# A change to a kernel

A Trainium2 kernel in raw Bass. Each change is traced through the code before it is run; then its result is given, and at the end why.

## The inputs

The reference program's inputs, by name, type and shape:

~~~text
x: float32 [625, 768]
src: int32 [10000]
dst: int32 [10000]
edge_type_4: int32 [10000]
L0_gnn_W1: float32 [4, 768, 768]
L0_gnn_root1: float32 [768, 768]
L0_gnn_b1: float32 [768]
L0_gnn_W2: float32 [4, 768, 768]
L0_gnn_root2: float32 [768, 768]
L0_gnn_b2: float32 [768]
L0_gnn_W3: float32 [4, 768, 768]
L0_gnn_root3: float32 [768, 768]
L0_gnn_b3: float32 [768]
L1_gnn_W1: float32 [768, 768]
L1_gnn_b1: float32 [768]
L1_gnn_W2: float32 [768, 768]
L1_gnn_b2: float32 [768]
L2_gnn_W1: float32 [768, 1024]
L2_gnn_a_src1: float32 [4, 256]
L2_gnn_a_dst1: float32 [4, 256]
L2_gnn_b1: float32 [1024]
L2_gnn_g1: float32 [1024]
L2_gnn_be1: float32 [1024]
L2_gnn_Wr1: float32 [768, 1024]
L2_gnn_br1: float32 [1024]
L2_gnn_W2: float32 [1024, 768]
L2_gnn_a_src2: float32 [1, 768]
L2_gnn_a_dst2: float32 [1, 768]
L2_gnn_b2: float32 [768]
L2_gnn_g2: float32 [768]
L2_gnn_be2: float32 [768]
L2_gnn_Wr2: float32 [1024, 768]
L2_gnn_br2: float32 [768]
L3_gnn_W1: float32 [768, 768]
L3_gnn_a_src1: float32 [8, 96]
L3_gnn_a_dst1: float32 [8, 96]
L3_gnn_b1: float32 [768]
L3_gnn_W2: float32 [768, 768]
L3_gnn_a_src2: float32 [1, 768]
L3_gnn_a_dst2: float32 [1, 768]
L3_gnn_b2: float32 [768]
~~~

## The kernel

This version passes the check below. Parts that the changes do not touch are left out, as marked.

~~~python
from contextlib import ExitStack
import concourse.bass as bass
from concourse import mybir
F32 = mybir.dt.float32
F32R = mybir.dt.float32r
BF16 = mybir.dt.bfloat16
FP16 = mybir.dt.float16
I32 = mybir.dt.int32
I16 = mybir.dt.int16
ALU = mybir.AluOpType
ACT = mybir.ActivationFunctionType
AX = mybir.AxisListType
# ... lines 13 to 16 left out
NB = N // BP
# ... lines 18 to 36 left out
HEADS3, C3 = 8, 96
# ... lines 38 to 56 left out
WPITCH = HW + 2 * HEADS3
# ... lines 58 to 65 left out
class Attention:
    def __init__(self, before, heads, c, k, pieces, residual, chunk, loops, events, kept):
        g = before
        self.index = g.index + 1 if g else 0
        self.heads, self.c, self.k, self.pieces, self.residual, self.chunk = heads, c, k, pieces, residual, chunk
        self.loops = loops
        self.w = c + 1
        self.by_head = not residual and heads > 1
        if self.by_head:
# ... lines 75 to 79 left out
        elif residual:
            self.units = [(h * self.w, self.w) for h, b in self.tiles]
        else:
            self.units = [(h * self.w, self.w) for h in range(heads)]
        self.gemm0 = g.gemm0 + len(g.banks) if g else 0
        self.head0 = g.head0 + g.heads if g else 0
        self.tile0 = g.tile0 + len(g.tiles) if g else 0
        self.unit0 = g.unit0 + len(g.units) if g else 0
        n = len(pieces)
        if residual:
            first = list(range(NB)) if g is None else [2, 0, 1, 3, 4]
            self.banks = first * n + [4 if i % 2 and (i < 10 or heads == 1) else 3 for i in range(NB * n)]
        else:
            self.banks = ([1, 2, 0, 3, 4] if heads > 1 else [0, 2, 3, 4, 1]) + [b % 8 for b in range(NB, NB * n)]
        self.end = chunk + (2 if residual else 1) * n * k
        self.events, self.kept_after = events, kept
        self.row_bank = 5 if residual else 2
        self.turn_banks = [5, 6, 7] if residual else [4, 5, 6, 7]
        self.parts = []
        for j in range(len(self.tiles)):
            for c in range(NB):
                if c == 0 or (j * NB + c) % 4 == 0:
                    self.parts.append([(j * NB + c) // 4, j, c, c + 1])
                else:
                    self.parts[-1][3] = c + 1
        self.turns = self.parts[-1][0] + 1
        self.part0 = g.part0 + len(g.parts) if g else 0
        self.turn0 = g.turn0 + g.turns if g else 0
        self.out_banks = 2 if self.by_head else 3 if residual else 4
        self.p_ring, self.g_ring = 4, 2
        self.source0 = (0 if g.index == 0 else g.source0 + len(g.tiles)) if g else 0
    def free_count(self, i):
        last = [j for j in range(i) if self.banks[j] == self.banks[i]]
        return self.gemm0 + last[-1] + 1 if last else 0
    def parts_of_tile(self, j):
        return self.part0 + max(i for i, p in enumerate(self.parts) if p[1] == j) + 1
    def parts_of_turn(self, v):
        return self.part0 + max(i for i, p in enumerate(self.parts) if p[0] == v) + 1
    def blocks_of_turn(self, v):
        return self.tile0 * NB + min(4 * (v + 1), len(self.tiles) * NB)
    def turns_within(self, tiles):
        return self.turns if tiles == len(self.tiles) else tiles * NB // 4
    def pair_bank(self, h):
        return 5 if self.residual else 4 if self.by_head else 2
    def out_bank(self, u):
# ... lines 125 to 131 stand in the diff
Q1 = Attention(Q0, 1, D, K8, PIECES, True, BASE_L2B, True, LONG_EVENTS, {})
Q2 = Attention(Q1, HEADS3, C3, KC, PIECES, False, BASE_L3, False, HEAD_EVENTS, {})
Q3 = Attention(Q2, 1, D, KC, PIECES, False, BASE_L3 + 2 * KC, False, PAIR_EVENTS, {})
LAYERS = (Q0, Q1, Q2, Q3)
A_ROWS = (("L2_gnn_a_src1", "L2_gnn_a_dst1"), ("L2_gnn_a_src2", "L2_gnn_a_dst2"),
          ("L3_gnn_a_src1", "L3_gnn_a_dst1"), ("L3_gnn_a_src2", "L3_gnn_a_dst2"))
PRE_RING = 4
def score_chunks():
    return [(i, p, k) for i, q in enumerate(LAYERS) for p in range(len(q.pieces)) for k in range(q.k)]
def score_slots():
    halves = [(1, 0, i) for i in range(H_UNITS)] + [(1, 1, i) for i in range(2 * NB, H_UNITS)]
    halves += [(2, 0, i) for i in range(1, H_UNITS)]
    chunks, table = list(range(len(PRE))), {}
    for at in halves:
        if chunks:
            n = 2 if PRE[chunks[0]][0] in (1, 3) else 1
            table[at], chunks = chunks[:n], chunks[n:]
    assert not chunks
    return table
PRE = score_chunks()
PRE_SLOTS = score_slots()
class Memory:
    def __init__(self, nc):
        base = (nc.sbuf_base + 63) // 64 * 64
        def at(name, shape, dt, offset):
            return nc.alloc_sbuf_tensor_at(name, shape, dt, offset=base + offset)
        self.ident = at("ident", [128, 128], F32, 0)
        self.ones = at("ones", [128, 16], F32, 512)
        small = 576
        wh = 1536
        wl = wh + WRING * WPITCH * 4
        raw = wl + WRING * WPITCH * 4
        x = raw + RAW * HW * 4
        xn = x + 30144
        ah = xn + D * NB * 4
        al = ah + 50112
        ci = al + 50176
        h = ci + 6272
        bias = h + 6208
        tail = bias + 9216
        assert base + tail + 4096 <= nc.sbuf_usable_end
        self.wh_pads = at("w_hi", [128, WRING, WPITCH], F32R, wh)
        self.wl_pads = at("w_lo", [128, WRING, WPITCH], F32R, wl)
        self.wh, self.wl = self.wh_pads[:, :, 0:HW], self.wl_pads[:, :, 0:HW]
        self.raw = at("w_raw", [128, RAW, HW], F32, raw)
# ... lines 177 to 239 left out
        self.before = at("strictly_before", [128, BP], BF16, tail + 3072)
# ... lines 241 to 267 left out
        self.al_neg2 = at("al_src_slope_negative", [128, NB, HEADS3], F32, bias + 5056)
# ... lines 269 to 280 left out
        self.elu = at("elu_exp", [128, 2, NB, C3], F32, ah + 56416 + 8 * 4 * N)
# ... lines 282 to 291 left out
        self.al = at("al", [128, NB, 2 * HEADS3], F32, ah + 99008)
        (self.al_src2, self.al_max) = (at(n, [128, NB, HEADS3], F32, ah + 99008 + 320 + 160 * i) for i, n in enumerate(
            ("al_src_slope", "al_max")))
        self.row12 = at("row_steep_flat", [128, 2, NB, HEADS3], F32, bias + 8832)
        self.al_parts = at("al_parts", [128, NB * 2 * HEADS3], F32R, bias + 8832)
        self.row_sel = at("row_select", [128, HEADS3], F32R, bias + 9152)
        self.al_sum = at("al_sum", [128, NB, HEADS3], F32, ah + 99008 + 640)
        self.row1, self.row2 = self.row12[:, 0, :, :], self.row12[:, 1, :, :]
        self.al_steep = at("al_src_steep", [128, NB, HEADS3], F32, ah + 56416 + 23840)
# ... lines 301 to 315 left out
def program(nc, x, src, dst, etype, weights, rgcn_bias, gcn_bias, vec, out):
    ctx = ExitStack()
    with ctx:
        nc.disable_value_cache = True
        mem = Memory(nc)
# ... lines 321 to 532 left out
        def source_tile(q, h, k):
            i = h % 2 * NB + k
            return mem.more[0:BP, i, :] if q.by_head and i < 6 else mem.tiles[0:BP, i - 5 if q.by_head else 1 + k, :]
        def scored(q, h, k):
            return q.source0 + h * NB + k + 1
        def made_by_vector(q, h, k):
            return scored(q, h, k) - LATE * (h if q is Q2 else HEADS3 if q is Q3 else 0)
        def made_late(h, k):
            return LATE * h + k - (NB - LATE) + 1
        def apart(q, h):
            return q.by_head and h > 0
# ... lines 544 to 556 left out
        def half_bias(piece):
            return mem.par[1][0:BP, piece * HW:piece * HW + HW].rearrange("p (h c) -> p h c", c=C3)
# ... lines 559 to 568 left out
        LAST = HEADS3 - 1
        LATE = 3
# ... lines 571 to 574 left out
        def feat(q, m, h0=0, h1=None):
            v = mem.feat[0:BP, 0:NB * q.heads * q.w].rearrange("p (m h w) -> p m h w", m=NB, h=q.heads)
            return v[:, m, h0:q.heads if h1 is None else h1, 0:q.c]
# ... lines 578 to 580 left out
        def features_of(q, piece):
            a, width = piece
# ... lines 583 to 645 left out
        def _(pool):
# ... lines 647 to 660 left out
            nc.gpsimd.memset(mem.ones[:, :], 1.0)
# ... lines 662 to 762 left out
            split_to(Q0.chunk + 26)
            pool.wait_ge(params_loaded, 16 * 3)
            for i in range(NB * len(Q0.pieces)):
                if i == 10:
                    q0_gain(0)
                elif i == 13:
                    q0_gain(1)
                q0_residual(i)
                if i == 4:
                    split_to(Q0.chunk + 31)
                elif i == 8:
# ... lines 774 to 790 left out
            split_to(Q1.chunk + 24)
# ... lines 792 to 811 left out
            for i, t in enumerate(late_counts):
                nc.gpsimd.tensor_copy(t, mem.ctot[0:BP, NB - LATE + i, 0:N]).then_inc(rows_added, 1)
            pool.wait_ge(rows_added, 1 + NB + LATE)
            def late_product(h, i):
                t = source_tile(Q2, h, NB - LATE + i)
                pool.wait_ge(tile_exp, scored(Q2, h, NB - LATE + i))
                nc.gpsimd.tensor_tensor(t, t, late_counts[i], ALU.mult).then_inc(late_ready, 1)
            def feature_bias(piece, m):
                pool.wait_ge(gemm_read, Q2.gemm0 + piece * NB + m + 1)
                f = feat(Q2, m, piece * (HEADS3 // 2), (piece + 1) * (HEADS3 // 2))
                nc.gpsimd.tensor_tensor(f, f, half_bias(piece), ALU.add).then_inc(feat_biased, 1)
            def unit_sum(h):
                e, t = mem.elu[0:BP, h % 2, :, :], strip(h)
# ... lines 825 to 832 left out
            for h in range(HEADS3):
                for i in range(LATE):
# ... lines 835 to 846 left out
        def _(act):
# ... lines 848 to 881 left out
            def h_hi(i, m, u, scale=None):
                act.wait_ge(h_done, i + 1)
                p, slot = span(m), i % 2
                if scale is None:
# ... lines 886 to 926 left out
            for step in plan:
# ... lines 928 to 931 left out
                elif step[0] == "tile" and step[1] == 0 and step[2] in ACT_SOURCES:
                    sources(ACT_SOURCES[step[2]])
                elif step[0] == "copy":
                    copy_sources(*step[1:])
                elif step[0] == "root":
# ... lines 937 to 939 left out
                    if last_sweep is not None:
# ... lines 941 to 943 left out
                elif step[0] == "sweep":
# ... lines 945 to 957 left out
            for i in range(H_LAYER):
# ... lines 959 to 965 left out
                elif i < 4 + (NREL - 1) * NB:
# ... lines 967 to 974 left out
            def load_chunk(c):
# ... lines 976 to 989 left out
                act.dma_start(mem.pre_raw[:, c % PRE_RING, :],
                              weights[q.chunk + p * q.k + k:q.chunk + p * q.k + k + 1, :, :].rearrange("a p n -> p (a n)")
# ... lines 992 to 1044 left out
                    for p in range(UNITS):
                        turn_hi_g(p)
            def load_row(name, row, width):
                act.dma_start(row[0:BP, 0:width],
                              vec[name].rearrange("(a n) -> a n", a=1).to_broadcast([BP, width])
                              ).then_inc(params_loaded, 16)
            chunks_split = [ACT_SPLITS]
            def split_hi(end):
                for c in range(chunks_split[0], min(end, NCHUNKS)):
                    act.wait_ge(raw_loaded[c % RAW], 16 * (c // RAW + 1))
                    act.wait_ge(w_used, c - WRING + 1)
                    nc.scalar.activation(mem.wh[:, c % WRING, :], mem.raw[:, c % RAW, :], ACT.Copy
                                         ).then_inc(w_hi_ready, 1)
                chunks_split[0] = max(chunks_split[0], min(end, NCHUNKS))
            def keep_row(h):
                act.wait_ge(row_sent, h + 1)
                a = row_col(Q0)
                nc.scalar.activation(kept_row(h), ps[0:BP, a:a + N], ACT.Copy, scale=1.0 - SLOPE).then_inc(row_kept, 1)
            def keep_flat(q, h):
                if apart(q, h):
                    act.wait_ge(flat_sent, h)
                else:
                    act.wait_ge(pair_sent, q.head0 + h - HEADS2 + 1)
                nc.scalar.activation(blocks(flat_row(h)), pair_row(q, h, 1)[:, :, 0:BP], ACT.Copy).then_inc(flat_kept, 1)
            def source_exp(q, h, k):
                t = source_tile(q, h, k)
                act.wait_ge(tile_scored, scored(q, h, k))
                nc.scalar.activation(t, t, ACT.Exp, bias=mem.al_src2[0:BP, k, h:h + 1]).then_inc(tile_exp, 1)
            def source_below(h, k):
                t = source_tile(Q2, h, k)
                act.wait_ge(tile_scored, scored(Q2, h, k))
                nc.scalar.activation(t, t, ACT.Relu, bias=mem.al_neg2[0:BP, k, h:h + 1], scale=-1.0).then_inc(below_zero, 1)
            def source_exp_below(h, k):
                t = source_tile(Q2, h, k)
                act.wait_ge(below_zero, made_late(h, k))
                nc.scalar.activation(t, t, ACT.Exp, scale=-1.0).then_inc(tile_exp, 1)
            exps_made = {q.index: 0 for q in LAYERS}
            def exps(q, tiles):
                for v in range(exps_made[q.index], q.turns_within(tiles)):
                    act.wait_ge(g_turned, q.blocks_of_turn(v))
                    last = min(4 * v + 4, len(q.tiles) * NB)
                    for n in range(4 * v, last):
                        h, b = q.tiles[n // NB]
                        t = turned_part(q, v, n, n + 1)
# ... lines 1089 to 1100 stand in the diff
                    if g < NB:
                        ins = nc.scalar.activation(mem.al[0:BP, m, 0:2 * q.heads], bank(bank_, HW, HW + 2 * q.heads), ACT.Copy)
                        if g == NB - 1:
                            ins.then_inc(al_ready, 1)
                        elif q is Q2:
                            ins.then_inc(al_read, 1)
                    a, width = q.pieces[piece % n]
                    b = bank(bank_, 0, width)
                    if q is Q2 and g < NB - 1:
                        continue
                    if q is Q2 and g == NB - 1:
                        act.wait_ge(gemm_read, Q2.gemm0 + NB - 1)
                    if a % q.c == 0 and width % q.c == 0:
                        ins = nc.scalar.activation(feat(q, m, a // q.c, (a + width) // q.c),
                                                   b.rearrange("p (h c) -> p h c", c=q.c), ACT.Copy)
                    else:
                        for h, p, e, off in features_of(q, (a, width)):
                            ins = nc.scalar.activation(feat_flat(q, m, h * q.w + p, h * q.w + e),
                                                       b[:, off:off + e - p], ACT.Copy)
                    ins.then_inc(gemm_read, 1)
                    if g == NB - 1:
                        act.wait_ge(al_turned, q.index + 1)
                        w, a = 2 * q.heads, row_col(q)
                        nc.scalar.activation(mem.al_T[0:w, 0:4 * BP], ps[0:w, a:a + 4 * BP], ACT.Copy)
                        nc.scalar.activation(mem.al_T[0:w, 4 * BP:N], ps[0:w, a + 512:a + 512 + BP], ACT.Copy).then_inc(al_copied, 1)
                        if q.index:
# ... lines 1127 to 1133 stand in the diff
                    elif piece == 1 and q is Q1 and m == NB - 1:
                        for k in range(NB):
                            source_exp(q, 0, k)
                    if g in loads:
                        load_row(*loads[g])
                    if m == NB - 1:
                        for step, h in q.kept_after.get(piece, ()):
                            split_hi(q.chunk + q.k + step + 7)
                            keep_row(h)
            def last_hi(g):
                piece, m = g // NB, g % NB
                act.wait_ge(gemm_done, Q3.gemm0 + g + 1)
                nc.scalar.activation(mem.last_hi[0:BP, m, piece * HW:piece * HW + HW], bank(Q3.banks[g], 0, HW), ACT.Copy
                                     ).then_inc(feat_hi_ready, 1)
            def prob_hi(k):
                act.wait_ge(tile_ready, made_by_vector(Q3, 0, k))
                nc.scalar.activation(mem.prob_hi[k][0:BP, :], source_tile(Q3, 0, k), ACT.Copy).then_inc(prob_hi_ready, 1)
            def last_features():
                for m in range(NB):
                    if m == NB - 1:
                        split_hi(Q3.chunk + WRING)
                    act.wait_ge(gemm_done, Q3.gemm0 + m + 1)
                    ins = nc.scalar.activation(mem.al[0:BP, m, 0:2], bank(Q3.banks[m], HW, HW + 2), ACT.Copy)
                    if m == NB - 1:
                        ins.then_inc(al_ready, 1)
                    last_hi(m)
                act.wait_ge(al_turned, Q3.index + 1)
                a = row_col(Q3)
                nc.scalar.activation(mem.al_T[0:2, 0:4 * BP], ps[0:2, a:a + 4 * BP], ACT.Copy)
                nc.scalar.activation(mem.al_T[0:2, 4 * BP:N], ps[0:2, a + 512:a + 512 + BP], ACT.Copy).then_inc(al_copied, 1)
                split_hi(NCHUNKS)
                keep_flat(Q3, 0)
                source_exp(Q3, 0, 0)
                source_exp(Q3, 0, 1)
                for k in range(NB):
                    prob_hi(k)
                    last_hi(NB + k)
                    if k + 2 < NB:
                        source_exp(Q3, 0, k + 2)
            def residual_read(q, i):
                n = len(q.pieces)
                p, m = i // NB, i % NB
                if m == NB - 1:
                    split_hi(min(q.chunk + (n + p + 1) * q.k + min(q.k + 1, 8), q.end + (5 if q.index else 4)))
# ... lines 1178 to 1202 left out
            split_hi(Q0.chunk + KC + 4)
            act.wait_ge(counts_kept, 1)
            def load_part(name, row, a, width, done):
                act.dma_start(row[0:BP, 0:width],
# ... lines 1207 to 1210 left out
            split_hi(Q0.chunk + 26)
# ... lines 1212 to 1226 left out
            for j in range(4 * NB + 7):
# ... lines 1228 to 1240 left out
                if j == 17:
                    split_hi(Q0.end + AHEAD)
            act.wait_ge(layer_ready, NB)
            load_part("L2_gnn_b2", par[1], 0, D, b2_loaded)
            split_hi(Q0.end + AHEAD)
# ... lines 1246 to 1252 left out
            split_hi(Q1.chunk + 25)
            for i in range(NB + 1):
                residual_read(Q1, i)
            for s in range(NB + 2):
                if s + 1 < NB:
                    residual_read(Q1, NB + s + 1)
                if s == NB - 1:
                    split_hi(Q1.end + 7)
                if s < NB:
                    q1_read(s, 0)
                    if s == 0:
                        act.wait_ge(feat_biased, 2 * NB)
                        load_part("L3_gnn_b1", par[1], 0, D, heads_bias_loaded)
                elif s == NB:
                    split_hi(Q1.end + AHEAD)
                if 0 <= s - 2 < NB:
                    turn_hi(T_Q[2], KC, mem.xh, ACT.Copy, s - 2)
                if 0 <= s - 1 < NB:
                    std(4)(s - 1)
                    norm(4, x_res, x_res)(s - 1)
                if s < NB:
                    q1_read(s, 1)
                    std(3)(s)
                    norm(3, x_res, x_res)(s)
            load_part("L3_gnn_b2", par[0], 0, D, last_bias_loaded)
            split_hi(Q1.end + AHEAD)
            feature_product(Q2)
            def elu_exp(h):
                if h < LAST:
                    act.wait_ge(part_read, Q2.unit0 + h + 1)
                else:
                    act.wait_ge(last_scaled, 1)
                if h >= 2:
                    act.wait_ge(layer_ready, NB + h - 1)
                nc.scalar.activation(mem.elu[0:BP, h % 2, :, :], strip(h), ACT.Exp).then_inc(elu_out, 1)
                if h < LAST:
                    nc.scalar.activation(strip(h), strip(h), ACT.Relu).then_inc(elu_pos, 1)
            def turn_hi_x3(n):
                m, i = X3_UNITS[n]
                u = unit(KC, m, i)
                act.wait_ge(turned, T_Q[3] + n + 1)
                nc.scalar.activation(unit_out(mem.xh, u), unit_in(X3_BANKS[n], u), ACT.Copy).then_inc(xT_hi_ready, 1)
            def head_read(h):
                act.wait_ge(z_ready, len(Q0.units) + NB + h + 1)
                for m in range(NB):
                    ins = nc.scalar.activation(strip(h)[:, m, :], head_out(h)[:, m, 0:C3], ACT.Copy,
                                               scale=mem.z[0:BP, m, h % 2:h % 2 + 1])
                ins.then_inc(part_read, 1)
            def head_exps(h):
                for k in range(NB - LATE):
                    source_exp(Q2, h, k)
                for k in range(NB - LATE, NB):
                    source_below(h, k)
# ... lines 1306 to 1312 stand in the diff
                        turn_hi_x3(n)
                if h + 1 < HEADS3:
                    keep_flat(Q2, h + 1)
                if h:
                    head_read(h - 1)
                if h + 1 < HEADS3:
                    head_exps(h + 1)
                else:
                    elu_exp(h - 1)
                split_hi(min(chunks_split[0] + 3, Q2.end + AHEAD))
            elu_exp(LAST)
            for n in range(NB, 2 * NB):
                turn_hi_x3(n)
            last_features()
            for s in range(NB - 1):
                std(5)(s)
                norm(5, x_nat, x_res)(s)
            std(5)(NB - 1)
            norm(5, lambda m: x_nat(m)[:, 0:HW], lambda m: x_res(m)[:, 0:HW])(NB - 1)
            act.wait_ge(normed[5], NB)
            act.dma_start(out.rearrange("(m p) d -> p m d", p=BP)[:, NB - 1, 0:HW], mem.xres[0:BP, NB - 1, 0:HW]
                          ).then_inc(stored, 16)
        @block.vector
        def _(dve):
            steps = [0]
            def link(ins):
                steps[0] += 1
                ins.then_inc(vchain, 1)
                dve.wait_ge(vchain, steps[0])
            def turn_lo(u0, k, dst_hi, dst_lo, relu, m, banks=RING_BANKS):
                for i in range(2):
                    dve.wait_ge(xT_hi_ready, u0 + (2 * m + i + 1))
                    u = unit(k, m, i)
                    o, i_, h = (unit_out(dst_lo, u), unit_in(turn_bank(2 * m + i, banks), u),
                                unit_out(dst_hi, u).bitcast(F32))
                    if relu:
                        ins = nc.vector.scalar_tensor_tensor(o, i_, 0.0, h, ALU.max, ALU.subtract)
                    else:
                        ins = nc.vector.tensor_tensor(o, i_, h, ALU.subtract)
                    ins.then_inc(xT_lo_ready, 1)
            dve.wait_ge(edges_loaded, 48)
            for i, t in enumerate((mem.src_f, mem.dst_f, mem.typ_f)):
                ins = nc.vector.tensor_copy(t[0:BP, :], mem.edges_i[0:BP, i, :])
            link(ins)
# ... lines 1357 to 1459 left out
            for step in plan:
                if step[0] == "fill":
                    fill(step[1])
                elif step[0] == "sorted":
# ... lines 1464 to 1466 left out
                elif step[0] == "weights":
                    weights_lo(*step[1:])
                elif step[0] == "lower":
                    turn_lo(0, KC, mem.xh, mem.xl, False, step[1])
                elif step[0] == "tile":
# ... lines 1472 to 1476 left out
                elif step[0] == "odd":
                    decode(*step[1:])
            def h_lo(i, m, u, scale=None):
# ... lines 1480 to 1482 left out
                if scale is None:
# ... lines 1484 to 1585 left out
            def relation_sum(l, f, r, m):
# ... lines 1587 to 1592 left out
                elif l == 0:
                    dve.wait_ge(early_read, 2 * NB)
                    plus = o
                elif l < RLAYERS - 1:
# ... lines 1597 to 1625 left out
            def weight_sum(raw, row, out):
# ... lines 1627 to 1630 left out
                return nc.vector.tensor_tensor_reduce(
                    out=mem.pre_out[:, n % 2, 0:raw.shape[-1]], in0=raw, in1=row, scale=1.0, scalar=0.0,
# ... lines 1633 to 1669 left out
            def scores_split(i):
                q = LAYERS[i]
                w, first = 2 * q.heads, q.chunk % WRING
# ... lines 1673 to 1682 left out
            def beside(l, f, i):
# ... lines 1684 to 1724 left out
                if l == RLAYERS - 1:
                    if f == 0 and i == 0:
                        dve.wait_ge(xres_ready, NB)
                    if f == 1:
                        if i < NB:
                            stat(i, 0, x_nat(i, 0, HW))
                        elif i < 2 * NB:
                            gcn_lo(i - NB)
                        elif i == 2 * NB + 1:
                            over_rows(2 * NREL + 1, mem.ch, 0, 512)
                        elif i == 2 * NB + 2:
# ... lines 1736 to 1778 left out
            def masks(n):
# ... lines 1780 to 1784 left out
                row = bank(7, 0, e - a)
                nc.vector.tensor_scalar(mem.mask_loop[0:BP, m, a:e], row, 0.0, NEG, ALU.is_equal, ALU.mult)
                ins = nc.vector.tensor_scalar(mem.mask_plain[0:BP, m, a:e], row, 0.0, NEG, ALU.is_equal, ALU.mult)
                if a <= m * BP < e:
                    link(ins)
                    link(nc.vector.tensor_tensor(mem.diag[0:BP, :], row[:, m * BP - a:m * BP - a + BP],
# ... lines 1791 to 1843 left out
            def last_lo(g):
                piece, m = g // NB, g % NB
                dve.wait_ge(feat_hi_ready, g + 1)
                part = slice(piece * HW, piece * HW + HW)
# ... lines 1848 to 1853 left out
            def scores_begin(q):
                if q is Q3:
                    one = mem.ones[0:BP, 0:2 * NB].rearrange("p (m c) -> p m c", m=NB)
# ... lines 1857 to 1865 left out
                if q is Q2:
                    dve.wait_ge(heads_bias_loaded, 16)
                    for m in range(NB - 1):
# ... lines 1869 to 1871 left out
                        nc.vector.tensor_tensor(feat(Q2, m, 0, HEADS3 // 2), f, half_bias(0), ALU.add).then_inc(gemm_read, 1)
                if q is Q3:
# ... lines 1874 to 1880 left out
                if q is Q3:
# ... lines 1882 to 1884 left out
                if q is Q2:
# ... lines 1886 to 1891 left out
            def largest(q, h, m):
# ... lines 1893 to 1895 left out
                elif m == 0:
# ... lines 1897 to 1905 left out
            def columns(q, h, end):
                if h == end:
                    return
                dve.wait_ge(max_done, (q.head0 + end) * NB)
                u, m_, d = mem.al_sum[0:BP, :, h:end], mem.al_max[0:BP, :, h:end], mem.al[0:BP, :, q.heads + h:q.heads + end]
                link(nc.vector.tensor_tensor(u, m_, d, ALU.add))
                link(nc.vector.scalar_tensor_tensor(m_, u, SLOPE, u, ALU.mult, ALU.max))
                nc.vector.tensor_tensor(mem.row1[0:BP, :, h:end], d, m_, ALU.subtract)
                ins = nc.vector.scalar_tensor_tensor(mem.row2[0:BP, :, h:end], d, SLOPE, m_, ALU.mult, ALU.subtract)
                ins.then_inc(cols_ready, end - h)
            parts_made = {q.index: 0 for q in LAYERS}
            def probs(q, tiles):
                cnt = mem.cnt_loop if q.loops else mem.ctot
                end = [i for i, part in enumerate(q.parts) if part[0] < q.turns_within(tiles)][-1] + 1
                for v, j, c0, c1 in q.parts[parts_made[q.index]:end]:
# ... lines 1921 to 1923 left out
                    if i >= 0 and c0 == 0:
                        if not q.by_head:
                            dve.wait_ge(part_done, q.unit0 + i + 1)
                        elif i % NB == NB - 1:
# ... lines 1928 to 1934 left out
            def score(q, h, k):
                if k == 0:
                    dve.wait_ge(pair_sent, q.head0 + h - HEADS2 + 1)
                    dve.wait_ge(flat_kept, q.head0 + h - HEADS2 + 1)
                    if q.by_head and h >= 2:
                        dve.wait_ge(part_done, q.unit0 + h - 1)
                nc.vector.scalar_tensor_tensor(blocks(source_tile(q, h, k)), pair_row(q, h, 0)[:, :, 0:BP],
                                               mem.al_steep[0:BP, k, h:h + 1], blocks(flat_row(h)), ALU.add, ALU.max
                                               ).then_inc(tile_scored, 1)
            def finish(q, h, k):
                cnt, t = mem.cnt_loop if q.loops else mem.ctot, source_tile(q, h, k)
                dve.wait_ge(tile_exp, scored(q, h, k))
                nc.vector.scalar_tensor_tensor(t, t, 1.0, cnt[0:BP, k, 0:N], ALU.min, ALU.mult).then_inc(tile_ready, 1)
            def maxima(q, h):
                for m in range(NB):
                    largest(q, h, m)
            def scores_of(q, h):
                maxima(q, h)
                columns(q, h, h + 1)
# ... lines 1954 to 1994 left out
            for h in range(HEADS2):
                scores_of(Q0, h)
# ... lines 1997 to 2034 left out
                link(stat(b, 1, x_res(b, HW, D)))
                var(4, b)
            scores_begin(Q1)
            scores_of(Q1, 0)
            for step in (score, finish):
                for k in range(NB):
                    step(Q1, 0, k)
            dve.wait_ge(b2_loaded, 16)
            for m in range(NB):
                q1_feature_bias(m)
            for s in range(NB + 2):
                if s < NB:
                    dve.wait_ge(part_done, Q1.unit0 + 2 * s + 1)
                    inverse(mem.z[0:BP, s, 0:1], bank(Q1.out_bank(2 * s), HW, HW + 1), False).then_inc(z_ready, 1)
                    q1_stat(s, 0)
                if 0 <= s - 2 < NB:
                    turn_lo(T_Q[2], KC, mem.xh, mem.xl, False, s - 2)
                if 0 <= s - 1 < NB:
                    q1_out(s - 1)
                    shift(4)(s - 1)
                if s < NB:
                    link(q1_stat(s, 1))
                    var(3, s)
                    shift(3)(s)
            def head_z(h):
                dve.wait_ge(part_done, Q2.unit0 + h + 1)
                if h >= 2:
                    dve.wait_ge(part_read, Q2.unit0 + h - 1)
                inverse(mem.z[0:BP, :, h % 2], head_out(h)[:, :, C3], True).then_inc(z_ready, 1)
            def last_head():
                e, t, z = mem.elu[0:BP, LAST % 2, :, :], strip(LAST), mem.z[0:BP, :, LAST % 2:LAST % 2 + 1]
                dve.wait_ge(part_done, Q2.unit0 + HEADS3)
                link(inverse(mem.z[0:BP, :, LAST % 2], head_out(LAST)[:, :, C3], True))
                nc.vector.tensor_tensor(t, head_out(LAST)[:, :, 0:C3], z.to_broadcast([BP, NB, C3]), ALU.mult
                                        ).then_inc(last_scaled, 1)
                dve.wait_ge(last_scaled, 1)
                dve.wait_ge(elu_out, HEADS3)
                link(nc.vector.tensor_scalar(e, e, 1.0, -1.0, ALU.min, ALU.add))
                nc.vector.scalar_tensor_tensor(t, t, 0.0, e, ALU.max, ALU.add).then_inc(last_ready, 1)
            def turn_lo_x3(n):
                m, i = X3_UNITS[n]
                u = unit(KC, m, i)
                dve.wait_ge(xT_hi_ready, T_Q[3] + n + 1)
                nc.vector.tensor_tensor(unit_out(mem.xl, u), unit_in(X3_BANKS[n], u), unit_out(mem.xh, u).bitcast(F32),
# ... lines 2079 to 2093 stand in the diff
                if h:
                    head_z(h - 1)
                if h + 3 < HEADS3:
                    maxima(Q2, h + 3)
                if h + 1 < HEADS3:
                    head_scores(h + 1)
            for n in range(NB):
                turn_lo_x3(n)
            last_head()
            for n in range(NB, 2 * NB):
                turn_lo_x3(n)
            dve.sem_inc(part_read, 1)
            def last_half(b, half):
                dve.wait_ge(part_done, Q3.unit0 + 2 * b + half + 1)
                a = 0 if half else HW
                t = mem.xn[0:BP, b, a:a + HW]
                dve.wait_ge(res_biased, b + 1)
                link(nc.vector.scalar_tensor_tensor(t, bank(Q3.out_bank(2 * b + half), 0, HW), mem.z[0:BP, b, 0:1],
                                                    x_res(b, a, a + HW), ALU.mult, ALU.add))
                dve.sem_inc(part_read, 1)
                return stat(b, 1 - half, t)
            scores_begin(Q3)
            scores_of(Q3, 0)
            score(Q3, 0, 0)
            score(Q3, 0, 1)
            finish(Q3, 0, 0)
            for k in range(NB):
                if k + 2 < NB:
                    score(Q3, 0, k + 2)
                if k + 1 < NB:
                    finish(Q3, 0, k + 1)
                prob_lo(k)
                last_lo(NB + k)
            for s in range(NB):
                dve.wait_ge(part_done, Q3.unit0 + 2 * s + 1)
                link(inverse(mem.z[0:BP, s, 0:1], bank(Q3.out_bank(2 * s), HW, HW + 1), True))
                last_half(s, 0)
                link(last_half(s, 1))
                var(5, s)
                shift(5)(s)
            dve.wait_ge(shift_ready[5], NB)
            nc.vector.tensor_scalar(x_res(NB - 1, HW), x_nat(NB - 1, HW), mem.std[0:BP, NB - 1:NB],
                                    mem.shift[0:BP, NB - 1:NB], ALU.mult, ALU.add).then_inc(half_normed, 1)
        @block.tensor
        def _(pe):
# ... lines 2139 to 2165 left out
            def aggregate(counts, s, slot, i, after_gemm, free=None, width=HW):
                pe.wait_ge(h_lo_ready, i + 1)
                p = span(s)
                for m in range(NB):
                    if s == 0 and free is not None:
# ... lines 2171 to 2267 left out
            def tile_sums(s, t):
                if t == 0 and s:
                    begin_sweep(s)
                elif t == 0:
# ... lines 2272 to 2287 left out
            for step in plan:
                if step[0] == "perms":
                    permute(step[1])
                elif step[0] == "turn":
# ... lines 2292 to 2294 left out
                elif step[0] == "root":
                    early(*step[1:], step[1:] in ((0, 1), (1, 1)))
                elif step[0] == "tile":
# ... lines 2298 to 2329 left out
            def wait_bank(l, u):
# ... lines 2331 to 2333 left out
                elif l == 0:
                    return
                elif v < 0 and l == 1:
                    pe.wait_ge(h_lo_ready, H_LAYER + v + 1)
                elif v < 0:
                    pe.wait_ge(root_read, (l - 1) * 2 * NB + v + 1)
                elif v % HALF < H_UNITS:
# ... lines 2341 to 2367 left out
            def relations(l, f, first=0):
                for i in range(first, H_UNITS):
# ... lines 2370 to 2376 left out
                    elif l == 0 and f == 1:
# ... lines 2378 to 2406 left out
            def gcn_product(layer, f, s):
# ... lines 2408 to 2411 left out
                elif layer == 0 and n == 2:
                    pe.wait_ge(xT_lo_ready, T_L1 - UNITS + 7)
                elif layer == 0:
# ... lines 2415 to 2417 left out
                elif f == 0:
# ... lines 2419 to 2484 left out
            def first_piece(q, xh, xl, u0, m):
# ... lines 2486 to 2496 left out
                gemm_block(bank(q.banks[m], 0, width), xh, xl, m, q.k, q.chunk, q.chunk, width, True).then_inc(gemm_done, 1)
                owed[0] = m == NB - 1
            def chunk_block(q, xh, xl, piece, j, m):
                n = len(q.pieces)
                c = q.chunk + piece * q.k + j
                slot, width = c % WRING, q.pieces[piece % n][1]
# ... lines 2503 to 2505 left out
                g = piece * NB + m
# ... lines 2507 to 2518 left out
                elif m == NB - 1:
                    ins.then_inc(w_used, 1)
            def residual_unit(q, xh, xl, i):
                n = len(q.pieces)
                p, m = i // NB, i % NB
                g, c, width = NB * n + i, q.chunk + (n + p) * q.k, q.pieces[p][1]
# ... lines 2525 to 2537 left out
            def send_row(q, h):
# ... lines 2539 to 2543 left out
                for p, e, a, z in score_pieces(row_col(q)):
                    one, row = mem.row_sel[0:w, h:h + 1], mem.al_T[0:w, a:z]
                    if (z - a) % 2:
                        one, row = one.bitcast(F32), row.bitcast(F32)
                    ins = nc.tensor.matmul(ps[0:BP, p:e], one.to_broadcast([w, BP]), row, start=True, stop=True)
                ins.then_inc(row_sent, 1)
            def send_columns(q, h):
# ... lines 2551 to 2553 left out
                if q.by_head and h < 2:
                    pe.wait_ge(gemm_read, q.gemm0 + NB + 2 + h)
                for i in (1, 0):
                    for m in range(NB):
                        row = mem.row12[0:BP, i, m, h:h + 1]
                        ins = nc.tensor.matmul(pair_row(q, h, i)[:, m, 0:BP], row.to_broadcast([BP, BP]),
# ... lines 2560 to 2591 left out
            def sum_tile(q, j, between=None):
# ... lines 2593 to 2600 left out
                if q.heads == 1:
                    sum_unit(q, j, 2 * j).then_inc(part_done, 1)
                    if between is not None:
# ... lines 2604 to 2607 left out
            def sum_head(h, first, end):
                if h == 0 and first == 0:
                    pe.wait_ge(gemm_read, Q2.gemm0 + NB * len(Q2.pieces))
                if h in (0, HEADS3 // 2):
                    pe.wait_ge(feat_biased, 2 * NB + (1 if h == 0 else 1 + NB))
                if h >= 2 and first == 0:
                    pe.wait_ge(part_read, Q2.unit0 + h - 1)
                for k in range(first, end):
                    if k >= NB - LATE:
                        pe.wait_ge(late_ready, made_late(h, k))
                    else:
                        pe.wait_ge(tile_ready, made_by_vector(Q2, h, k))
                    for b in range(NB):
                        ins = nc.tensor.matmul(bank(Q2.out_bank(h), b * Q2.w, b * Q2.w + Q2.w), source_tile(Q2, h, k)[:, nodes(b)],
                                               feat_flat(Q2, k, h * Q2.w, h * Q2.w + Q2.w), start=(k == 0 and b == 0),
                                               stop=(k == NB - 1), skip_group_check=True)
                        if owed[0]:
                            ins.then_inc(w_used, 1)
                            owed[0] = False
                if end == NB:
                    ins.then_inc(part_done, 1)
            def turn_x3(n):
                m, i = X3_UNITS[n]
                if i:
                    pe.wait_ge(layer_ready, NB + LAST)
                    pe.wait_ge(last_ready, 1)
                else:
                    pe.wait_ge(layer_ready, NB + 4)
                    pe.wait_ge(max_done, (Q2.head0 + HEADS3) * NB)
                    if n >= 2:
                        pe.wait_ge(tile_scored, scored(Q2, LAST, NB - 1))
                used = [p for p in range(n) if X3_BANKS[p] == X3_BANKS[n]]
                if used:
                    pe.wait_ge(xT_lo_ready, T_Q[3] + used[-1] + 1)
                b = X3_BANKS[n] * 512
                for j, (c, _) in enumerate(unit(KC, m, i)):
                    ins = nc.tensor.transpose(ps[:, b + j * BP:b + (j + 1) * BP], of(mem.resid)(m, c), mem.ident[0:BP, 0:BP])
                ins.then_inc(turned, 1)
            def chunks_and_scores(q, xh, xl):
                def events(p):
                    for what, h in q.events.get(p, ()):
                        if what == "scores":
                            turn_scores(q)
                        elif what == "row":
# ... lines 2652 to 2658 stand in the diff
                            events(p)
                            chunk_block(q, xh, xl, piece, j, m)
                            p += 1
                    for m in range(NB):
                        for j in range(whole, q.k):
                            events(p)
                            chunk_block(q, xh, xl, piece, j, m)
                            p += 1
            def turn_unit(column, u0, n, k, banks):
                used = [p for p in range(n) if turn_bank(p, banks) == turn_bank(n, banks)]
                if used:
                    pe.wait_ge(xT_lo_ready, u0 + used[-1] + 1)
                b = turn_bank(n, banks) * 512
                for j, (c, _) in enumerate(unit(k, n // 2, n % 2)):
                    ins = nc.tensor.transpose(ps[:, b + j * BP:b + (j + 1) * BP], column(n // 2, c), mem.ident[0:BP, 0:BP])
                ins.then_inc(turned, 1)
            def q0_begin(m):
                first_piece(Q0, mem.xh, mem.xl, T_Q[0], m)
            turn_q0 = turn_normed(1, T_Q[0])
            for m in range(NB):
                if m == NB - 1:
                    pe.wait_ge(mask_read, 2 * NB)
                    turn_q0(0)
                gcn_sum(1, 1, m)
            for m in range(NB):
                if m < NB - 1:
                    turn_q0(m + 1)
                q0_begin(m)
            chunks_and_scores(Q0, mem.xh, mem.xl)
            def turn_x8(n):
                pe.wait_ge(layer_ready, n // 2 + 1)
                if n < 2:
                    pe.wait_ge(gemm_read, Q0.gemm0 + NB * len(Q0.pieces) + (15 if n else 10))
                turn_unit(of(mem.resid), T_Q[1], n, K8, X8_BANKS)
            for i, tiles in ((0, (0, 1)), (1, (2,)), (2, ()), (3, ())):
                residual_unit(Q0, mem.xh, mem.xl, i)
                for j in tiles:
                    turn_tile(Q0, j)
            for j in range(4 * NB):
                sum_tile(Q0, j)
                if j + 3 < 4 * NB:
                    turn_tile(Q0, j + 3)
                for i in Q0_BESIDE.get(j, ()):
                    residual_unit(Q0, mem.xh, mem.xl, i)
# ... lines 2703 to 2736 left out
            for h in range(HEADS3):
# ... lines 2738 to 2740 left out
                if h + 3 < HEADS3:
# ... lines 2742 to 2745 left out
            def q3_half(i, m):
# ... lines 2747 to 2754 left out
                for j in range(i * (KC // 2), (i + 1) * (KC // 2)):
                    if m == 0:
                        pe.wait_ge(w_lo_ready, Q3.chunk + j + 1)
                    slot = (Q3.chunk + j) % WRING
# ... lines 2759 to 2810 left out
def weight_stream(i):
    import numpy as np
    chunks = []
    for layer in "123":
# ... lines 2815 to 2818 left out
        for piece in PIECES:
            for m in rel if layer == "1" else rel + [root]:
                chunks += lay_chunks([(m, [piece])])
# ... lines 2822 to 2854 left out
~~~

## The check

Each version is built for the chip and then run in the instruction-level simulator with its race detector on. The run must end, and the outputs must be finite and agree with the reference within bounds. A version can fail by a data race, a semaphore race, a deadlock, NaN or inf, wrong values, a read of memory that it has not written, or a refusal by the build. The simulator fills memory that was never written with NaN and refuses most reads of bytes that still belong to an earlier tile. The race detector takes semaphore waits and drains, with what follows from them, as order. Queue order serves between TensorE's matmuls and transposes, except in the row-tile case below; on another engine it does not order a compute instruction's write after an earlier compute instruction's read, whatever the distance. It also counts as data races, when nothing orders them, two engines on one PSUM bank and 32-partition quadrant, reads included; two matmuls from different row tiles of one tiling mode into one bank and quadrant; and two Pool instructions in which different Q7 cores both read or both write the same 16 partitions, the cores being counted from each operand's start partition. A wait on an engine's compute instruction covers its earlier compute instructions. Most reads of SBUF or PSUM bytes last written under another tensor's name are refused, padding included.

## Change 1, to the kernel above

~~~diff
--- before.py
+++ after.py
@@ -125,7 +125,7 @@
         return (5, 6, 2, 3)[u % 4] if self.index == 3 else u % self.out_banks
 PAIR_EVENTS = {3: (("scores", 0),), 6: (("row", 0),), 16: (("send", 0),)}
 LONG_EVENTS = {3: (("scores", 0),), 6: (("row", 0),), 24: (("send", 0),)}
-HEAD_EVENTS = {2: (("scores", 0),), 5: (("row", 0),), 14: (("row", 1),), 23: (("row", 2),), 26: (("send", 0),)}
+HEAD_EVENTS = {2: (("scores", 0),), 4: (("row", 0),), 12: (("row", 1),), 20: (("row", 2),), 21: (("send", 0),)}
 Q0 = Attention(None, HEADS2, C2, KC, PIECES1, True, BASE_L2, True,
                {4: (("scores", 0),), 10: (("row", 0),), 20: (("row", 1),), 35: (("row", 2),), 50: (("row", 3),)},
                {0: ((1, 0), (4, 1)), 1: ((7, 2), (10, 3))})
@@ -1089,12 +1089,22 @@
                         ins = nc.scalar.activation(t, t, ACT.Exp, bias=mem.al_src2[0:BP, n % NB, h:h + 1])
                     ins.then_inc(exp_done, 1)
                 exps_made[q.index] = max(exps_made[q.index], q.turns_within(tiles))
+            def first_exps(k):
+                if k < NB - LATE:
+                    source_exp(Q2, 0, k)
+                else:
+                    source_below(0, k)
+                    source_exp_below(0, k)
             def feature_product(q, loads={}):
                 n = len(q.pieces)
                 for g, bank_ in enumerate(q.banks[0:NB * n]):
                     piece, m = g // NB, g % NB
                     if m == 0 and piece:
-                        split_hi(q.chunk + (piece + 1) * q.k + 8)
+                        split_hi(q.chunk + (piece + 1) * q.k + (7 if q is Q2 else 8))
+                        if q is Q2:
+                            nc.scalar.activation(mem.elu[0:1, 0, 0, 0:1], mem.ones[0:1, 0:1], ACT.Exp)
+                    if piece and q is Q2 and m >= 2:
+                        first_exps(m - 2)
                     elif g == NB - 1:
                         split_hi(q.chunk + WRING)
                     act.wait_ge(gemm_done, q.gemm0 + g + 1)
@@ -1127,7 +1137,7 @@
                             split_hi(q.chunk + q.k + 10)
                         else:
                             split_hi(q.chunk + q.k + 8)
-                    elif piece == 1 and q is Q2 and m == 2:
+                    elif piece == 1 and q is Q2 and m == 1:
                         keep_flat(q, 0)
                     elif piece == 1 and q is Q1 and m == 0:
                         keep_flat(q, 0)
@@ -1306,7 +1316,8 @@
                     source_exp_below(h, k)
                     if k == NB - LATE and h >= 2:
                         elu_exp(h - 2)
-            head_exps(0)
+            for k in range(3, NB):
+                first_exps(k)
             for h in range(HEADS3):
                 if h == LAST:
                     for n in range(NB):
@@ -2079,15 +2090,18 @@
                                         ALU.subtract).then_inc(xT_lo_ready, 1)
             scores_begin(Q2)
             def head_scores(h):
-                for k in range(NB):
-                    if k == NB - LATE + 1:
-                        if h % 2:
-                            columns(Q2, h + 1, min(h + 3, HEADS3))
-                        for i in range(NB - LATE):
-                            finish(Q2, h, i)
+                at = NB - LATE + 1 if h else NB
+                for k in range(at):
                     score(Q2, h, k)
-            scores_of(Q2, 0)
-            scores_of(Q2, 1)
+                if h % 2:
+                    columns(Q2, h + 1, min(h + 3, HEADS3))
+                for k in range(NB - LATE):
+                    finish(Q2, h, k)
+                for k in range(at, NB):
+                    score(Q2, h, k)
+            maxima(Q2, 0)
+            maxima(Q2, 1)
+            columns(Q2, 0, 2)
             maxima(Q2, 2)
             head_scores(0)
             for h in range(HEADS3):
@@ -2652,7 +2666,7 @@
                             send_row(q, h)
                         else:
                             send_columns(q, h)
-                p, whole = 0, q.k - 2
+                p, whole = 0, q.k - (3 if q.by_head else 2)
                 for piece in range(1, len(q.pieces)):
                     for j in range(whole):
                         for m in range(NB):
~~~

### Trace

1. The diff in order.
- `HEAD_EVENTS`: Q2's score events on PE move from 2/5/14/23/26 to 2/4/12/20/21.
- ACT `first_exps(k)`: new helper on source tiles, `tile_scored`, `below_zero`, `tile_exp`.
- `feature_product`: Q2 split limit 8 to 7, a one-element Exp into `mem.elu`, `first_exps(m - 2)` from m = 2, and an `elif` under a new `if`.
- `keep_flat(q, 0)`: from m == 2 to m == 1.
- `head_exps(0)` becomes `first_exps(3)` and `first_exps(4)`.
- DVE `head_scores` reordered for h = 0; `columns(Q2, 0, 2)` replaces two single calls.
- PE `whole`: `q.k - 3` for `by_head`.

2. Constants. `al_T[..., 4 * BP:N]` with `NB` blocks gives NB = 5. Q2 has two pieces of 4 heads × 96 = 384 columns. The widths and space sums fit KC = 6, N = 625, BP = 125 and WRING = 10, but the defining lines are left out. `by_head` holds only for Q2. Its banks are [1, 2, 0, 3, 4] and then 5, 6, 7, 0, 1.

3. PE run of piece 1. With whole = 3, p = 0..14 covers j = 0..2 for all m. Then m = 0 ends at p = 17, m = 1 at 20, m = 2 at 23, m = 3 at 26, m = 4 at 29. `events(p)` precedes the chunk, so row 2 is issued before p = 20, and send before p = 21. Each m still accumulates in its own bank, so the new nesting opens no second group in one bank.

4. Does the send at p = 21 wait for something only later PE work gives? `pe.wait_ge(gemm_read, q.gemm0 + NB + 2 + h)` with h = 0 needs NB + 2: piece 1, m = 0 and m = 1. Both finished on PE by p = 20. ACT increments `gemm_read` for m = 1 before it reaches `keep_flat(q, 0)`, which waits for `pair_sent`. So the order is read m = 1, send, keep flat, with no cycle. With the old whole = 4, m = 1 ended at 23; the whole change is what makes 21 possible.

5. Does ACT reach m = 1 at all? At piece 1, m = 0, `split_hi(q.chunk + 12 + 7)` ends at chunk 18 and waits `w_used >= c - WRING + 1`. For WRING = 10 that is chunk + 9. By p = 14, PE has released the six chunks of piece 0 (the owed one included, by `owed`) and j = 0..2: exactly nine. With the limit 8 it would need ten, released at p = 27, behind the send; 7 avoids that cycle. The old whole = 4 gave ten, which agrees with the old 8.

6. Who feeds the send's columns? DVE runs `maxima(Q2, 0)`, `maxima(Q2, 1)`, `columns(Q2, 0, 2)`. Rows 0 and 1 go out at p = 4 and 12, so the wait `max_done >= (head0 + 2) * NB` needs nothing after p = 12. `cols_ready` rises by `end - h` = 2, the same total as two calls. `maxima(Q2, 2)` then needs row 2, issued at p = 20 ahead of the send. The row's bank-reuse wait lies in left-out lines; the maxima that it could need come earlier on DVE. No cycle appears.

7. ACT and DVE on head 0. At m = 2 ACT runs `source_exp(Q2, 0, 0)`, waiting for `tile_scored`. DVE's `score(Q2, 0, 0)` waits for `pair_sent` and `flat_kept`, both given before. DVE now scores k = 0..4 without a wait on `tile_exp`, then columns only for odd h, then `finish` 0 and 1. At m = 3, k = 1; at m = 4, k = 2: `source_below(0, 2)` makes `below_zero` 1 and `made_late(0, 2)` = 0 + 2 - 2 + 1 = 1. After the pieces, k = 3 and 4 give 2 and 3. Each tile is exponentiated once, in ascending k, so `tile_exp` matches `scored`. PE's m = 2..4 write banks 7, 0, 1 and need no read of m = 2 in the printed lines, so ACT's pause there holds nothing.

8. For h > 0, at = 3: score 0..2, columns if odd, finish 0 and 1, score 3 and 4, as before. At h = 1, `columns(Q2, 2, 4)` needs head 3's maxima, done in the h = 0 trip. Same sequence.

9. PSUM. The pair rows start at bank 4; the gemm_read wait on m = 0 and 1 (banks 5, 6) suggests that head 0's pair lies in 4..6; the slice itself is left out. DVE's score reads those while PE writes 7, 0, 1. ACT's `keep_flat` reads first, and DVE waits for `flat_kept`, so the two do not read one bank together. The Trainium skill's PSUM page makes even two readers in one bank and quadrant a collision; that wait closes it.

10. The `elif`. For g = 4, piece = 0, so the new `if` is false and `g == NB - 1` still splits. For m = 0 of piece 1 the new `if` is false as m < 2, and g = 5 misses the `elif`. Q1 and Q3 behave as before.

11. The one-element Exp. It reads `mem.ones`, written by Pool's `memset` at the start; ACT has since waited on long chains that follow Pool's early work. Source and destination are SBUF float32, legal for ScalarE. It warms the exp table; the Trainium skill's ScalarE page puts a switch at about 2.7 µs. Does the written byte belong to something live? `elu` begins at ah + 56416 + 20000 = ah + 76416 and ends at ah + 80256, where `al_steep` begins, so neither overlaps. The printed addresses do not share that byte; others, the `xh`, `xl` and `feat` addresses among them, are left out. `elu_exp(0)` later rewrites the element on ACT, before any reader of `elu`.

12. Earlier writes to `mem.more`. `score` starts after p = 21 instead of 26, still inside the piece-1 gemm, so a tenant read by that gemm would have clashed already at 26. A narrower clash is not visible. Pool's own split limits are left out; a limit past chunk 18 would now wait for ACT's split at the end of trip h = 0.

13. Weighing. The tightest point is the PE send at p = 21 against ACT's split: nine releases needed, nine given. The riskiest new access is the early write into `elu`, closed against the printed neighbours by its address range, with hidden tenants the remaining doubt. No printed line yields a fault, so a pass is forecast.

Verdict before the run: it passes the check (chance of passing: 71 in 100).

### Result

The version passed the check. It also gave the right result on a Trainium2 chip.

## Why change 1 passed

A near version deadlocked:

~~~text
DeadlockException: Deadlock detected!
simulate(): machine quiescent with 53 timeline(s) still parked — deadlock:
  core 0 I-1058: parked on SemWait { wait: SyncWait { sync_type: semaphore, id: 151, ant_name: Some("w_hi_ready"), wait_mode: sem_ge_imm, wait_value: Some(292), wait_reg: None }, receive_overhead_ns: 35 }
  core 0 I-17031: parked on SemWait { wait: SyncWait { sync_type: semaphore, id: 201, ant_name: Some("gemm_read"), wait_mode: sem_ge_imm, wait_value: Some(57), wait_reg: None }, receive_overhead_ns: 29 }
[cut]
~~~

From that version to this one:

~~~diff
--- before.py
+++ after.py
@@ -1101,5 +1101,5 @@
                     piece, m = g // NB, g % NB
                     if m == 0 and piece:
-                        split_hi(q.chunk + (piece + 1) * q.k + 8)
+                        split_hi(q.chunk + (piece + 1) * q.k + (7 if q is Q2 else 8))
                         if q is Q2:
                             nc.scalar.activation(mem.elu[0:1, 0, 0, 0:1], mem.ones[0:1, 0:1], ACT.Exp)
~~~

The tightest place is ACT's `split_hi` at the head of piece 1 of Q2, before any read of that piece. With `(7 if q is Q2 else 8)` its last chunk is chunk + 18. Taking KC = 6 and WRING = 10, `act.wait_ge(w_used, c - WRING + 1)` asks for chunk + 9. By p = 14 PE has released the six chunks of piece 0 and j = 0 to 2 of piece 1, nine in all. ACT goes on to read m = 0 and m = 1, and the `send` at p = 21 finds its `gemm_read`.

The near version kept 8, so the split reached chunk + 19 and asked for chunk + 10. Chunk j = 3 is released only at m = 4, p = 27, behind the send, while the send waits for reads that ACT makes after the split. That closes a cycle.

The message fits: `gemm_read` at 57 is likely the send's `q.gemm0 + NB + 2 + h` with h = 0, which needs gemm0 = 50. The `w_hi_ready` wait at 292 is likely a consumer of the missing split; the message names no instruction's engine.

In the passing kernel `whole` was `q.k - 2`, so ten chunks were free by p = 19 and 8 was safe. The rule comes from the code's waits.

The trace in hindsight. The forecast was right. Step 5 decided it: nine releases asked, nine given by p = 14, and with 8 a tenth that comes only at p = 27, behind the send. The near version's deadlock is the cycle that step describes. KC = 6 and WRING = 10 were assumed from left-out lines; given KC = 6, a pass at 7 and a hang at 8 fit only WRING = 10. Steps 9, 11 and 12 rested on left-out slices, addresses and split limits; the pass shows that the checker found no fault there, and the correct chip result adds to it without proving every order.

To carry over. When a change reorders chunk products or moves a send that waits on another engine's reads, recount the ring releases made ahead of that send against the highest chunk the reading engine must split before it reads.
